# Issuing the small setup parameter loads from the SP queue instead of the Activation queue, placed around the first expert-weight ring loads

A Trainium2 kernel in raw Bass, reviewed for correctness before it was run.

## The reference

~~~python
import numpy as np
import jax
import jax.numpy as jnp
def _softmax(x, axis=-1):
    return jax.nn.softmax(x, axis=axis)
def _gelu(x):
    return jax.nn.gelu(x, approximate=True)
def _silu(x):
    return jax.nn.silu(x)
def _sigmoid(x):
    return jax.nn.sigmoid(x)
def _layernorm(x, axis=-1, eps=1e-05):
    m = jnp.mean(x, axis=axis, keepdims=True)
    v = jnp.var(x, axis=axis, keepdims=True)
    return (x - m) / jnp.sqrt(v + eps)
def _scatter_add(tgt, idx, src, axis=0):
    return tgt.at[idx].add(src)
def _segment_sum(src, seg, n):
    return jax.ops.segment_sum(src, seg, n)
kernel_name = 'mk_seq_postln_d1_jaxref_r8_17b564'
def setup_inputs(seed: int=0):
    np.random.seed(seed)
    _w = jnp.asarray
    def _L0_attn_setup():
        import jax, jax.numpy as jnp
        import numpy as np
        D_MODEL = 128
        N_HEADS = 8
        D_STATE = 64
        HEAD_DIM = 64
        EXPAND = 2
        D_INNER = N_HEADS * HEAD_DIM
        BATCH = 2
        SEQ = 512
        def _ssd_scan(X, delta, B_ssm, C_ssm, A_log):
            neg_A = -jnp.exp(A_log)
            def step(h, inp):
                X_t, d_t, B_t, C_t = inp
                dA = jnp.exp(d_t * neg_A)
                dB = d_t[..., None] * B_t[:, None, :]
                h = dA[..., None, None] * h + X_t[..., None] * dB[:, :, None, :]
                y_t = jnp.einsum('bhpn,bn->bhp', h, C_t)
                return (h, y_t)
            b, t, hh, p = X.shape
            n = B_ssm.shape[-1]
            h0 = jnp.zeros((b, hh, p, n), dtype=X.dtype)
            xs = (jnp.swapaxes(X, 0, 1), jnp.swapaxes(delta, 0, 1), jnp.swapaxes(B_ssm, 0, 1), jnp.swapaxes(C_ssm, 0, 1))
            h_last, ys = jax.lax.scan(step, h0, xs)
            return (jnp.swapaxes(ys, 0, 1), h_last)
        def _reference_tuple_inner(x, Wz, Win, Wzg, Wout, dt_bias, A_log, D_param):
            b, t, _ = x.shape
            z = x @ Wz
            ssm_in = x @ Win
            B_ssm = ssm_in[..., :D_STATE]
            C_ssm = ssm_in[..., D_STATE:2 * D_STATE]
            dt_raw = ssm_in[..., 2 * D_STATE:2 * D_STATE + N_HEADS]
            X = ssm_in[..., 2 * D_STATE + N_HEADS:].reshape(b, t, N_HEADS, HEAD_DIM)
            delta = jax.nn.softplus(dt_raw + dt_bias)
            y, h_last = _ssd_scan(X, delta, B_ssm, C_ssm, A_log)
            y = y + D_param[None, None, :, None] * X
            y_flat = y.reshape(b, t, D_INNER)
            z_gated = jax.nn.silu(z) @ Wzg
            output = y_flat * z_gated @ Wout
            return (output, h_last)
        key = jax.random.key(seed)
        ks = jax.random.split(key, 6)
        s = 0.02
        x = jax.random.normal(ks[0], (BATCH, SEQ, D_MODEL), dtype=jnp.float32)
        Wz = jax.random.normal(ks[1], (D_MODEL, D_MODEL * EXPAND), dtype=jnp.float32) * s
        Win = jax.random.normal(ks[2], (D_MODEL, 2 * D_STATE + N_HEADS + D_INNER), dtype=jnp.float32) * s
        Wzg = jax.random.normal(ks[3], (D_MODEL * EXPAND, D_INNER), dtype=jnp.float32) * s
        Wout = jax.random.normal(ks[4], (D_INNER, D_MODEL), dtype=jnp.float32) * s
        dt_bias = jnp.full((N_HEADS,), np.log(0.1), dtype=jnp.float32)
        A_log = jnp.log(jnp.arange(1, N_HEADS + 1, dtype=jnp.float32))
        D_param = jnp.ones((N_HEADS,), dtype=jnp.float32)
        return {'x': x, 'Wz': Wz, 'Win': Win, 'Wzg': Wzg, 'Wout': Wout, 'dt_bias': dt_bias, 'A_log': A_log, 'D_param': D_param}
    _L0_attn_in = _L0_attn_setup()
    def _L0_ffn_setup():
        import jax, jax.numpy as jnp
        import numpy as np
        K = 3
        TAU = 1.0
        EPS = 1e-08
        def _route_dense(z, k, tau):
            topi = jax.lax.top_k(z, k)[1]
            topv = jnp.take_along_axis(z, topi, axis=1)
            w = jax.nn.softmax(topv / (tau + EPS), axis=1)
            N, L = z.shape
            dw = jnp.zeros((N, L), z.dtype)
            dw = dw.at[jnp.arange(N)[:, None], topi].add(w)
            return dw
        def _apply_mixture(x, dw, W):
            y = jnp.zeros((x.shape[0], W.shape[1]), x.dtype)
            for e in range(W.shape[0]):
                y = y + x @ W[e].T * dw[:, e:e + 1]
            return y
        key = jax.random.key(seed)
        ks = jax.random.split(key, 8)
        B, T, D_in, H, D_out, L, d_addr = (4, 256, 128, 512, 128, 12, 64)
        def unitize(U):
            U = U - U.mean(axis=1, keepdims=True)
            return U / (jnp.linalg.norm(U, axis=1, keepdims=True) + EPS)
        x = jax.random.normal(ks[0], (B, T, D_in), jnp.float32)
        P_w = jax.random.normal(ks[1], (d_addr, D_in), jnp.float32) / np.sqrt(D_in)
        U1 = unitize(jax.random.normal(ks[2], (L, d_addr), jnp.float32))
        U2 = unitize(jax.random.normal(ks[3], (L, d_addr), jnp.float32))
        U3 = unitize(jax.random.normal(ks[4], (L, d_addr), jnp.float32))
        W1 = jax.random.normal(ks[5], (L, H, D_in), jnp.float32)
        W1 = W1 / jnp.linalg.norm(W1.reshape(L, -1), axis=1)[:, None, None]
        W2 = jax.random.normal(ks[6], (L, D_out, H), jnp.float32)
        W2 = W2 / jnp.linalg.norm(W2.reshape(L, -1), axis=1)[:, None, None]
        b2 = jax.random.normal(ks[7], (L, D_out), jnp.float32)
        b2 = b2 / jnp.linalg.norm(b2, axis=1, keepdims=True)
        return {'x': x, 'P_w': P_w, 'U1': U1, 'U2': U2, 'U3': U3, 'W1': W1, 'W2': W2, 'b2': b2}
    _L0_ffn_in = _L0_ffn_setup()
    _d = {'L0_attn_x': _L0_attn_in['x'], 'L0_attn_Wz': _L0_attn_in['Wz'], 'L0_attn_Win': _L0_attn_in['Win'], 'L0_attn_Wzg': _L0_attn_in['Wzg'], 'L0_attn_Wout': _L0_attn_in['Wout'], 'L0_attn_dt_bias': _L0_attn_in['dt_bias'], 'L0_attn_A_log': _L0_attn_in['A_log'], 'L0_attn_D_param': _L0_attn_in['D_param'], 'L0_ffn_P_w': _L0_ffn_in['P_w'], 'L0_ffn_U1': _L0_ffn_in['U1'], 'L0_ffn_U2': _L0_ffn_in['U2'], 'L0_ffn_U3': _L0_ffn_in['U3'], 'L0_ffn_W1': _L0_ffn_in['W1'], 'L0_ffn_W2': _L0_ffn_in['W2'], 'L0_ffn_b2': _L0_ffn_in['b2']}
    _x0 = _d['L0_attn_x']
    _d['L0_attn_x'] = jax.random.normal(jax.random.fold_in(jax.random.key(seed), 1), (16, 512, 128), dtype=_x0.dtype)
    del _x0
    return _d
def reference(L0_attn_x, L0_attn_Wz, L0_attn_Win, L0_attn_Wzg, L0_attn_Wout, L0_attn_dt_bias, L0_attn_A_log, L0_attn_D_param, L0_ffn_P_w, L0_ffn_U1, L0_ffn_U2, L0_ffn_U3, L0_ffn_W1, L0_ffn_W2, L0_ffn_b2):
    def _L0_attn_ref(x, Wz, Win, Wzg, Wout, dt_bias, A_log, D_param):
        import jax, jax.numpy as jnp
        import numpy as np
        D_MODEL = 128
        N_HEADS = 8
        D_STATE = 64
        HEAD_DIM = 64
        EXPAND = 2
        D_INNER = N_HEADS * HEAD_DIM
        BATCH = 2
        SEQ = 512
        def _ssd_scan(X, delta, B_ssm, C_ssm, A_log):
            neg_A = -jnp.exp(A_log)
            def step(h, inp):
                X_t, d_t, B_t, C_t = inp
                dA = jnp.exp(d_t * neg_A)
                dB = d_t[..., None] * B_t[:, None, :]
                h = dA[..., None, None] * h + X_t[..., None] * dB[:, :, None, :]
                y_t = jnp.einsum('bhpn,bn->bhp', h, C_t)
                return (h, y_t)
            b, t, hh, p = X.shape
            n = B_ssm.shape[-1]
            h0 = jnp.zeros((b, hh, p, n), dtype=X.dtype)
            xs = (jnp.swapaxes(X, 0, 1), jnp.swapaxes(delta, 0, 1), jnp.swapaxes(B_ssm, 0, 1), jnp.swapaxes(C_ssm, 0, 1))
            h_last, ys = jax.lax.scan(step, h0, xs)
            return (jnp.swapaxes(ys, 0, 1), h_last)
        def _reference_tuple_inner(x, Wz, Win, Wzg, Wout, dt_bias, A_log, D_param):
            b, t, _ = x.shape
            z = x @ Wz
            ssm_in = x @ Win
            B_ssm = ssm_in[..., :D_STATE]
            C_ssm = ssm_in[..., D_STATE:2 * D_STATE]
            dt_raw = ssm_in[..., 2 * D_STATE:2 * D_STATE + N_HEADS]
            X = ssm_in[..., 2 * D_STATE + N_HEADS:].reshape(b, t, N_HEADS, HEAD_DIM)
            delta = jax.nn.softplus(dt_raw + dt_bias)
            y, h_last = _ssd_scan(X, delta, B_ssm, C_ssm, A_log)
            y = y + D_param[None, None, :, None] * X
            y_flat = y.reshape(b, t, D_INNER)
            z_gated = jax.nn.silu(z) @ Wzg
            output = y_flat * z_gated @ Wout
            return (output, h_last)
        return _reference_tuple_inner(x, Wz, Win, Wzg, Wout, dt_bias, A_log, D_param)[0]
    def _L0_ffn_ref(x, P_w, U1, U2, U3, W1, W2, b2):
        import jax, jax.numpy as jnp
        import numpy as np
        K = 3
        TAU = 1.0
        EPS = 1e-08
        def _route_dense(z, k, tau):
            topi = jax.lax.top_k(z, k)[1]
            topv = jnp.take_along_axis(z, topi, axis=1)
            w = jax.nn.softmax(topv / (tau + EPS), axis=1)
            N, L = z.shape
            dw = jnp.zeros((N, L), z.dtype)
            dw = dw.at[jnp.arange(N)[:, None], topi].add(w)
            return dw
        def _apply_mixture(x, dw, W):
            y = jnp.zeros((x.shape[0], W.shape[1]), x.dtype)
            for e in range(W.shape[0]):
                y = y + x @ W[e].T * dw[:, e:e + 1]
            return y
        B, T, D = x.shape
        x_flat = x.reshape(B * T, D)
        x_addr = x_flat @ P_w.T
        dw1 = _route_dense(x_addr @ U1.T, K, TAU)
        dw2 = _route_dense(x_addr @ U2.T, K, TAU)
        dw3 = _route_dense(x_addr @ U3.T, K, TAU)
        h = _apply_mixture(x_flat, dw1, W1)
        h = jax.nn.gelu(h, approximate=False)
        y = _apply_mixture(h, dw2, W2)
        y = y + dw3 @ b2
        return y.reshape(B, T, -1)
    x = L0_attn_x
    x = _layernorm(x + _L0_attn_ref(x, L0_attn_Wz, L0_attn_Win, L0_attn_Wzg, L0_attn_Wout, L0_attn_dt_bias, L0_attn_A_log, L0_attn_D_param), axis=-1)
    x = _layernorm(x + _L0_ffn_ref(x, L0_ffn_P_w, L0_ffn_U1, L0_ffn_U2, L0_ffn_U3, L0_ffn_W1, L0_ffn_W2, L0_ffn_b2), axis=-1)
    return x
_drawn_inputs = setup_inputs
def setup_inputs(seed=0):
    import zlib
    import numpy as np
    out = dict(_drawn_inputs(seed))
    spreads = {'L0_attn_dt_bias': (-2.3025851249694824, 0.6), 'L0_attn_D_param': (1.0, 0.6)}
    factors = {'L0_attn_Wz': 8.0,
     'L0_attn_Win': 8.0,
     'L0_attn_Wzg': 8.0,
     'L0_attn_Wout': 8.0,
     'L0_attn_A_log': 8.0,
     'L0_ffn_U1': 8.0,
     'L0_ffn_U2': 8.0,
     'L0_ffn_W1': 8.0,
     'L0_ffn_W2': 8.0}
    for name, (base, spread) in spreads.items():
        noise = np.random.default_rng([zlib.crc32(name.encode()), seed]).standard_normal(out[name].shape)
        drawn = base * np.exp(spread * noise) if base else spread * noise
        out[name] = jnp.asarray(drawn.astype(out[name].dtype))
    for name, factor in factors.items():
        out[name] = (out[name] * factor).astype(out[name].dtype)
    return out
~~~

## The kernel before

This version passed the check below.

Parts that the change does not touch are left out, as marked.

~~~python
from contextlib import ExitStack
import numpy as np
import concourse.bass as bass
from concourse import mybir
F32 = mybir.dt.float32
F32R = mybir.dt.float32r
I32 = mybir.dt.int32
U32 = mybir.dt.uint32
ALU = mybir.AluOpType
ACT = mybir.ActivationFunctionType
AX = mybir.AxisListType
P = 128
D = 128
NB, T = 16, 512
NC = T // P
H, HD, NS = 8, 64, 64
NQ = H // 2
DI = H * HD
DZ = 2 * D
NK = DZ // P
E, TOPK = 12, 3
HID = 512
NH = HID // P
NG = E * D // T
EG = E // NG
NR = 3
B2ROW = 32
DTROW = 64
LOROW = 32
LN_EPS = 1e-5
MIX_USES = (
# ... lines 32 to 44 left out
MIX_USE = {u[0]: n for n, u in enumerate(MIX_USES)}
NX = 3
# ... lines 47 to 59 left out
def layer_program(nc, x, Wz, Win, Wzg, Wout, dt_bias, A_log, D_param, P_w, U1T, U2T, U3T, W1T, W2T, b2, out):
    ctx = ExitStack()
    with ctx:
        def sb(name, shape, dt=F32):
            return ctx.enter_context(nc.sbuf_tensor(name, shape, dt))
        w1_hi, w1_lo = sb("w1_hi", [P, E, HID], F32R), sb("w1_lo", [P, E, HID], F32R)
        w2_hi, w2_lo = sb("w2_hi", [P, NH, E * D], F32R), sb("w2_lo", [P, NH, E * D], F32R)
        wbc_hi, wbc_lo = sb("wbc_hi", [P, 2 * NS], F32R), sb("wbc_lo", [P, 2 * NS], F32R)
        wz_hi, wz_lo = sb("wz_hi", [P, DZ], F32R), sb("wz_lo", [P, DZ], F32R)
        wx_hi, wx_lo = sb("wx_hi", [P, DI], F32R), sb("wx_lo", [P, DI], F32R)
        wzg_hi, wzg_lo = sb("wzg_hi", [P, NK, DI], F32R), sb("wzg_lo", [P, NK, DI], F32R)
        wbdt = sb("wbdt", [P, P])
        wout = sb("wout", [P, NQ, D])
        router = sb("router", [P, P])
        b2_sb = sb("b2_sb", [NS, D])
        ident, upper = sb("ident", [P, P]), sb("upper", [P, P])
        strict_r = sb("strict_r", [P, P], F32R)
        pick_f, pick = sb("pick_f", [P, E]), sb("pick", [P, E], F32R)
        pairs = sb("pairs", [P, DI], F32R)
        iota_i, iota_e = sb("iota_i", [P, E], I32), sb("iota_e", [P, E])
        bias_b, neg_a, d_col = sb("bias_b", [P, H]), sb("neg_a", [P, H]), sb("d_col", [P, NQ])
        x_in = sb("x_in", [P, NC, D])
        xT = sb("xT", [P, T])
        xT_hi, xT_lo = sb("xT_hi", [P, T], F32R), sb("xT_lo", [P, T], F32R)
        BT, CT = sb("BT", [NS, T]), sb("CT", [NS, T])
        B_tok = sb("B_tok", [P, NC, NS])
        Xd = sb("Xd", [P, NC, DI])
        Ua_hi, Ua_lo = sb("Ua_hi", [P, T], F32R), sb("Ua_lo", [P, T], F32R)
        Gm = sb("Gm", [P, NC, P])
        Wt = sb("Wt", [P, 2, 2 * T])
        S = sb("S", [NS, NC - 1, DI])
        pw, ut = S[:, 0, 0:D], S[:, 0, D:2 * D]
        decb = sb("decb", [P, T])
        yt = sb("yt", [P, T])
        zg = sb("zg", [P, NQ, T])
        dt_s = sb("dt_s", [P, 6, NC * H])
        delta, a = sb("delta", [P, NC, H]), sb("a", [P, NC, H])
        a_hi, a_lo = sb("a_hi", [P, NC, H], F32R), sb("a_lo", [P, NC, H], F32R)
        ends = sb("ends", [P, (NC - 1) * H])
        total = sb("total", [NS, NC * H])
        silu = Wt[:, 0, :].rearrange("p (k t) -> p k t", k=NK)
        pairs_f = Wt[:, 1, 0:DI]
        strict = Wt[:, 0, 0:P]
        Xde = Wt[:, :, :].rearrange("p a b -> p (a b)")[:, 0:(NC - 1) * DI].rearrange("p (c n) -> p c n", c=NC - 1)
        rows = sb("rows", [P, T])
        rows_s = sb("rows_s", [P, T], F32R)
        fbuf = sb("fbuf", [P, 4, T])
        x1 = fbuf[:, 0, :].rearrange("p (c d) -> p c d", c=NC)
        x1T = fbuf[:, 1, :]
        acc = sb("acc", [P, NC, D])
        acc_odd = sb("acc_odd", [P, D])
        wide = [fbuf[:, 2, :], fbuf[:, 3, :]]
        sp_hi, sp_lo = sb("sp_hi", [P, NH, T], F32R), sb("sp_lo", [P, NH, T], F32R)
        lg = fbuf[:, 3, 0:NC * NR * E].rearrange("p (g e) -> p g e", e=E)
        mx = fbuf[:, 3, NC * NR * E:NC * NR * (E + 8)].rearrange("p (g e) -> p g e", e=8)
        ix = sb("ix", [P, NC * NR, 8], U32)
        hot = fbuf[:, 2, 0:TOPK * NC * NR * E].rearrange("p (k g e) -> p k g e", k=TOPK, g=NC * NR)
        ssum, srec = sb("ssum", [P, NC * NR]), sb("srec", [P, NC * NR])
        dw2_new, dw2 = sb("dw2_new", [P, NC, E]), sb("dw2", [P, NC, E])
        dwpad = sb("dwpad", [P, NC, DTROW])
        st6, mv, nrm = sb("st6", [P, NC, 6]), sb("mv", [P, NC, 2]), sb("nrm", [P, 6, NC])
        xb = [ctx.enter_context(nc.psum_tensor(f"mix_bank{n}", [P, T], F32)) for n in range(NX)]
        hb = [ctx.enter_context(nc.psum_tensor(f"exp_bank{n}", [P, T], F32)) for n in range(NH)]
        rb = ctx.enter_context(nc.psum_tensor("row_bank", [P, T], F32))
        prods = {}
        def product(name, n, step=1):
            prods[name] = Product(ctx.enter_context(nc.semaphore(name)), name, n, step)
        for name, n in dict(
            ps_xT=1, xT=1, xT_lo=1, ps_dtB=1, dt_raw=1, dt_v=15, dt_s=2, dt_q=1, a_split=1, ps_BC=1, BC=1,
            ps_z=NK, tanh=NK, silu=NK, silu_hi=NK, silu_lo=NK, ps_X=NC, Xd=NC, ps_zg=NQ, zg=NQ,
            ps_G=1, Gm=1, ps_cum=1, cumexp=1, cum_hi=1, cum_lo=1, ps_ends=1, ends=1, Xde=NC - 1,
            ps_st=NC - 1, state=NC - 1, st_tmp=NC - 2, ps_decb=NQ, decb=NQ, Ua=2 * NQ, Ua_lo=2 * NQ, ps_seg=2 * NQ, segexp=2 * NQ,
            W=2 * NQ, ps_inter=NQ, inter=NQ, ps_XT=NQ, skip=NQ, ps_intra=NQ, y=NQ, gated=NQ, ps_out=1, v=1,
            ln1_v=7, ln1_s=2, x1=1, ps_x1T=1, x1T=1, ps_lg=1, lg=1, rt_v=8, rt_s=1, dw=1, ps_dwT=1, dwT=1, dw_hi=1,
            dw_lo=1, ps_row=E, xw=E, xw_hi=E, xw_lo=E, ps_h=E - 1, ps_h_full=NH, gelu=NH, gelu_hi=NH, gelu_lo=NH // 2, gelu_lo_v=NH // 2, ps_b2=1, acc=1,
            ps_y=NC * NG, comb=NC * (E + 1), ln2_v=7, ln2_s=2, o=1,
        ).items():
            product(name, n)
        product("x_in", 1, 16)
        product("stored", 1, 16)
        sems = {n: ctx.enter_context(nc.semaphore("set_" + n)) for n in
                ("mix_w", "win", "wbdt", "small", "decay_par", "ring0", "ring1", "ring2", "ring3", "w_hi", "w_lo0", "w_lo1", "masks", "cast", "chain", "alog", "ps_r", "router", "pad")}
        waited = {}
        def wait(eng, name, b, k=None):
            p = prods[name]
            v = b.off * p.n * p.step + (p.n if k is None else k) * p.step
            seen = waited.setdefault(id(eng), {})
            if (b.reg is None and v <= 0) or seen.get(name, -10**9) >= v:
                return
            seen[name] = v
            eng.wait_ge(p.sem, v if b.reg is None else b.reg * (p.n * p.step) + v)
        def alone(eng):
            eng.nop(nofuse=True)
        def sig(name, ins):
            p = prods[name]
            p.done += 1
            ins.then_inc(p.sem, p.step)
        def link(eng, name, b, ins, count):
            count[0] += 1
            sig(name, ins)
            wait(eng, name, b, count[0])
        def mm3(ps, pairs, start=True, stop=True, before=lambda j: None):
            last = None
            n = len(pairs)
            for j, (s_hi, s_lo, m_hi, m_lo) in enumerate(pairs):
                before(j)
                nc.tensor.matmul(ps, s_hi, m_hi, start=start and j == 0, stop=False)
                nc.tensor.matmul(ps, s_hi, m_lo, start=False, stop=False)
                last = nc.tensor.matmul(ps, s_lo, m_hi, start=False, stop=stop and j == n - 1)
            return last
        def mix_bank(b, use):
            n = MIX_USE[use]
            if n >= NX:
                before, owner = n - NX, b
            else:
                before, owner = max(m for m in range(len(MIX_USES)) if m % NX == n), b.prev()
            _, reader, k = MIX_USES[before]
            wait(nc.tensor, reader, owner, k)
            return xb[n % NX]
        def bank_of(use):
            return xb[MIX_USE[use] % NX]
        tok = lambda c: slice(c * P, (c + 1) * P)
        PE, DVE, AC, PO, SP = nc.tensor, nc.vector, nc.scalar, nc.gpsimd, nc.sync
        NW = 2 * E
        RING = 4
        mix_stage = Xd[:, :, :].rearrange("p c n -> p (c n)")
        st_win, st_wz = mix_stage[:, 0:648], mix_stage[:, 648:904]
        st_wzg = mix_stage[:, 904:904 + NK * DI].rearrange("p (k n) -> p k n", k=NK)
        def w_tile(k):
            if k < E:
                return W1T[:, k, :], w1_hi[:, k, :], w1_lo[:, k, :]
            kc, g = divmod(k - E, NG)
            cols = slice(g * T, (g + 1) * T)
            return W2T[kc * P:(kc + 1) * P, cols], w2_hi[:, kc, cols], w2_lo[:, kc, cols]
        def setup(eng):
            if eng is SP:
                SP.dma_start(x_in[:, :, :], x[0].rearrange("(c p) d -> p c d", p=P)).then_inc(prods["x_in"].sem, 16)
                SP.dma_start(st_win, Win[:, :]).then_inc(sems["win"], 16)
                SP.dma_start(st_wz, Wz[:, :]).then_inc(sems["mix_w"], 16)
                SP.dma_start(st_wzg, Wzg.rearrange("(k p) n -> p k n", p=P)).then_inc(sems["mix_w"], 16)
                for k in range(NW):
                    if k >= RING:
                        SP.wait_ge(sems["w_hi"], k - RING + 1)
                        SP.wait_ge(sems[f"w_lo{k % 2}"], (k - RING) // 2 + 1)
                        SP.wait_ge(sems[f"ring{k % RING}"], 16 * (k // RING))
                    SP.dma_start(fbuf[:, k % RING, :], w_tile(k)[0]).then_inc(sems[f"ring{k % RING}"], 16)
            if eng is PO:
                PO.memset(wbdt[:, :], 0.0).then_inc(sems["pad"], 1)
                PO.memset(ut, 0.0).then_inc(sems["pad"], 1)
                for m, v in ((ident[:, :], 0.0), (upper[:, :], 1.0), (strict, 1.0)):
                    PO.memset(m, v).then_inc(sems["masks"], 1)
                PO.memset(pick_f[:, :], 0.0).then_inc(sems["masks"], 1)
                PO.memset(pairs_f, 0.0).then_inc(sems["masks"], 1)
                PO.memset(dwpad[:, :, :], 0.0).then_inc(sems["masks"], 1)
                PO.memset(decb[:, 0:P], 0.0).then_inc(sems["masks"], 1)
                PO.iota(iota_i[:, :], pattern=[[1, E]], base=0, channel_multiplier=0).then_inc(sems["masks"], 1)
                PO.wait_ge(sems["masks"], 8)
                PO.affine_select(out=ident[:, :], in_=ident[:, :], compare_op=ALU.not_equal, fill=1.0, base=0,
                                 pattern=[[-1, P]], channel_multiplier=1).then_inc(sems["masks"], 1)
                PO.affine_select(out=upper[:, :], in_=upper[:, :], compare_op=ALU.is_ge, fill=0.0, base=0,
                                 pattern=[[1, P]], channel_multiplier=-1).then_inc(sems["masks"], 1)
                PO.affine_select(out=strict, in_=strict, compare_op=ALU.is_gt, fill=0.0, base=0,
                                 pattern=[[-1, P]], channel_multiplier=1).then_inc(sems["masks"], 1)
                PO.affine_select(out=pick_f[:, :], in_=pick_f[:, :], compare_op=ALU.not_equal, fill=1.0, base=0,
                                 pattern=[[-1, E]], channel_multiplier=1).then_inc(sems["masks"], 1)
                PO.affine_select(out=pairs_f, in_=pairs_f, compare_op=ALU.not_equal, fill=1.0, base=-DTROW,
                                 pattern=[[-1, H], [0, HD]], channel_multiplier=1).then_inc(sems["masks"], 1)
                PO.wait_ge(sems["masks"], 13)
                PO.affine_select(out=pick_f[:, :], in_=pick_f[:, :], compare_op=ALU.not_equal, fill=1.0, base=-LOROW,
                                 pattern=[[-1, E]], channel_multiplier=1).then_inc(sems["masks"], 1)
                PO.affine_select(out=pairs_f, in_=pairs_f, compare_op=ALU.not_equal, fill=1.0, base=-DTROW - LOROW,
                                 pattern=[[-1, H], [0, HD]], channel_multiplier=1).then_inc(sems["masks"], 1)
                PO.wait_ge(sems["decay_par"], 32)
                PO.wait_ge(sems["chain"], 4)
            if eng is DVE:
                DVE.wait_ge(sems["win"], 16)
                DVE.wait_ge(sems["pad"], 1)
                DVE.tensor_copy(wbdt[:, 0:NS], st_win[:, 0:NS]).then_inc(sems["wbdt"], 1)
                DVE.tensor_copy(wbdt[:, NS:NS + H], st_win[:, 2 * NS:2 * NS + H]).then_inc(sems["wbdt"], 1)
                win_parts = ((st_win[:, 0:2 * NS], wbc_hi[:, :], wbc_lo[:, :]), (st_win[:, 2 * NS + H:], wx_hi[:, :], wx_lo[:, :]))
                z_parts = ((st_wz, wz_hi[:, :], wz_lo[:, :]), (st_wzg, wzg_hi[:, :, :], wzg_lo[:, :, :]))
                for n, parts in enumerate((win_parts, z_parts)):
                    if n == 1:
                        DVE.wait_ge(sems["mix_w"], 32)
                        DVE.tensor_scalar(st_wzg, st_wzg, 0.5, None, ALU.mult).then_inc(sems["chain"], 1)
                        DVE.wait_ge(sems["chain"], 2)
                    for src, hi, _ in parts:
                        last = DVE.tensor_copy(hi, src)
                    last.then_inc(sems["chain"], 1)
                    DVE.wait_ge(sems["chain"], 1 + 2 * n)
                    for src, hi, lo in parts:
                        DVE.tensor_tensor(lo, src, hi.bitcast(F32), ALU.subtract).then_inc(sems["cast"], 1)
                DVE.wait_ge(sems["masks"], 15)
                DVE.tensor_copy(strict_r[:, :], strict).then_inc(sems["cast"], 1)
                DVE.tensor_copy(pick[:, :], pick_f[:, :]).then_inc(sems["cast"], 1)
                DVE.tensor_copy(pairs[:, :], pairs_f).then_inc(sems["cast"], 1)
                DVE.tensor_copy(iota_e[:, :], iota_i[:, :]).then_inc(sems["cast"], 1)
                for c in range(NC):
                    DVE.tensor_copy(rows_s[:, tok(c)], decb[:, 0:P]).then_inc(sems["cast"], 1)
                DVE.wait_ge(sems["cast"], 8 + NC)
            if eng is AC:
                AC.dma_start(bias_b[:, :], dt_bias.partition_broadcast(P)).then_inc(sems["decay_par"], 16)
                AC.dma_start(neg_a[:, :], A_log.partition_broadcast(P)).then_inc(sems["decay_par"], 16)
                for j in range(2):
                    AC.dma_start(d_col[j * HD:(j + 1) * HD, :],
                                 D_param.rearrange("(q j) -> j q", j=2)[j, :].partition_broadcast(HD),
                                 allow_slow_non_contiguous=True).then_inc(sems["small"], 16)
                AC.dma_start(wout[:, :, :], Wout.rearrange("(q p) n -> p q n", p=P)).then_inc(sems["small"], 16)
                AC.dma_start(pw, P_w[:, :]).then_inc(sems["small"], 16)
                AC.wait_ge(sems["pad"], 2)
                for r, u in enumerate((U1T, U2T, U3T)):
                    AC.dma_start(ut[:, r * E:(r + 1) * E], u[:, :]).then_inc(sems["small"], 16)
                AC.dma_start(b2_sb[B2ROW:B2ROW + E, :], b2[:, :]).then_inc(sems["small"], 16)
            if eng is PE:
                PE.wait_ge(sems["masks"], 15)
        def neg_a_ready(eng):
            if eng is AC:
                AC.wait_ge(sems["decay_par"], 32)
                AC.activation(neg_a[:, :], neg_a[:, :], ACT.Exp).then_inc(sems["alog"], 1)
            if eng is DVE:
                DVE.wait_ge(sems["alog"], 1)
                DVE.tensor_scalar(neg_a[:, :], neg_a[:, :], -1.0, None, ALU.mult).then_inc(sems["chain"], 1)
        def router_product(eng):
            if eng is PE:
                PE.wait_ge(sems["small"], 16 * 8)
                PE.wait_ge(sems["pad"], 2)
                PE.matmul(rb[:, 0:P], pw, ut, start=True, stop=True).then_inc(sems["ps_r"], 1)
            if eng is DVE:
                DVE.wait_ge(sems["ps_r"], 1)
                DVE.tensor_copy(router[:, :], rb[:, 0:P]).then_inc(sems["router"], 1)
        def split_expert_weights(eng, ks):
            for k in ks:
                _, hi, lo = w_tile(k)
                if eng is AC:
                    AC.wait_ge(sems[f"ring{k % RING}"], 16 * (k // RING + 1))
                    AC.copy(hi, fbuf[:, k % RING, :]).then_inc(sems["w_hi"], 1)
                if eng is (PO, DVE)[k % 2]:
                    eng.wait_ge(sems["w_hi"], k + 1)
                    eng.tensor_tensor(lo, fbuf[:, k % RING, :], hi.bitcast(F32), ALU.subtract).then_inc(sems[f"w_lo{k % 2}"], 1)
        def expert_weights_ready(eng):
            if eng in (PE, DVE, AC):
                eng.wait_ge(sems["w_lo0"], NW // 2)
                eng.wait_ge(sems["w_lo1"], NW // 2)
                eng.wait_ge(sems["w_hi"], NW)
            if eng is PE:
                eng.wait_ge(sems["router"], 1)
        def mix_x(eng, b):
            if eng is PE:
                wait(PE, "x_in", b)
                ps = mix_bank(b, "xT")
                for c in range(NC):
                    last = PE.transpose(ps[:, tok(c)], x_in[:, c, :], ident[:, :])
                sig("ps_xT", last)
            if eng is AC:
                wait(AC, "ps_xT", b)
                wait(AC, "ps_XT", b.prev())
                AC.copy(xT_hi[:, :], bank_of("xT")[:, :])
                sig("xT", AC.copy(xT[:, :], bank_of("xT")[:, :]))
            if eng is DVE:
                wait(DVE, "xT", b)
                wait(DVE, "ps_XT", b.prev())
                sig("xT_lo", DVE.tensor_tensor(xT_lo[:, :], xT[:, :], xT_hi[:, :].bitcast(F32), ALU.subtract))
        def mix_dt(eng, b):
            if eng is PE:
                wait(PE, "xT", b)
                ps = mix_bank(b, "dtB")
                for c in range(NC):
                    last = PE.matmul(ps[:, tok(c)], xT[:, tok(c)], wbdt[:, :], start=True, stop=True)
                sig("ps_dtB", last)
            ps = bank_of("dtB")[:, :].rearrange("p (c n) -> p c n", c=NC)
            e, u, den, one, m, q = (dt_s[:, n, :] for n in range(6))
            flat = delta[:, :, :].rearrange("p c h -> p (c h)")
            if eng is AC:
                wait(AC, "ps_dtB", b)
                wait(AC, "ps_st", b.prev())
                AC.copy(B_tok[:, :, :], ps[:, :, 0:NS])
                wait(AC, "Xd", b.prev())
                sig("dt_raw", AC.copy(delta[:, :, :], ps[:, :, NS:NS + H]))
                wait(AC, "dt_v", b, 4)
                sig("dt_s", AC.activation(e, e, ACT.Exp))
                wait(AC, "dt_v", b, 5)
                sig("dt_s", AC.activation(m, u, ACT.Ln))
            if eng is DVE:
                wait(DVE, "dt_v", b, 8)
                sig("dt_q", DVE.reciprocal(q, den))
            if eng is PO:
                n = [0]
                def step(ins):
                    link(PO, "dt_v", b, ins, n)
                    alone(PO)
                wait(PO, "dt_raw", b)
                step(PO.tensor_tensor(delta[:, :, :], delta[:, :, :], bias_b[:, :].unsqueeze(1).to_broadcast([P, NC, H]),
                                      ALU.add))
                step(PO.tensor_scalar(e, flat, 0.0, None, ALU.min))
                step(PO.tensor_scalar(flat, flat, 0.0, None, ALU.max))
                step(PO.tensor_tensor(e, e, flat, ALU.subtract))
                wait(PO, "dt_s", b, 1)
                alone(PO)
                step(PO.tensor_scalar(u, e, 1.0, None, ALU.add))
                step(PO.tensor_scalar(den, u, -1.0, None, ALU.add))
                step(PO.tensor_scalar(one, den, 0.0, None, ALU.is_equal))
                step(PO.tensor_tensor(den, den, one, ALU.add))
                wait(PO, "dt_q", b)
                step(PO.tensor_tensor(q, q, e, ALU.mult))
                wait(PO, "dt_s", b, 2)
                step(PO.tensor_tensor(q, q, m, ALU.mult))
                step(PO.tensor_tensor(one, one, e, ALU.mult))
                step(PO.tensor_tensor(q, q, one, ALU.add))
                step(PO.tensor_tensor(flat, flat, q, ALU.add))
                wait(PO, "ps_ends", b.prev())
                wait(PO, "Ua", b.prev())
                wait(PO, "Ua_lo", b.prev())
                step(PO.tensor_tensor(a[:, :, :], delta[:, :, :], neg_a[:, :].unsqueeze(1).to_broadcast([P, NC, H]), ALU.mult))
                step(PO.tensor_copy(a_hi[:, :, :], a[:, :, :]))
                sig("a_split", PO.tensor_tensor(a_lo[:, :, :], a[:, :, :], a_hi[:, :, :].bitcast(F32), ALU.subtract))
        def mix_bc(eng, b):
            if eng is PE:
                wait(PE, "xT_lo", b)
                ps = mix_bank(b, "BC")
                sig("ps_BC", mm3(ps[:, :], [(wbc_hi[:, :], wbc_lo[:, :], xT_hi[:, :], xT_lo[:, :])]))
            if eng is AC:
                wait(AC, "ps_BC", b)
                wait(AC, "ps_G", b.prev())
                wait(AC, "ps_inter", b.prev())
                AC.copy(BT[:, :], bank_of("BC")[0:NS, :])
                sig("BC", AC.copy(CT[:, :], bank_of("BC")[NS:2 * NS, :]))
        def mix_load_next(eng, b):
            if eng is SP:
                wait(SP, "ps_xT", b)
                wait(SP, "x1", b)
                sig("x_in", SP.dma_start(x_in[:, :, :], x_rows(Batch(b.reg, b.off + 1))))
        def x_rows(b):
            return x[b.index()].rearrange("(c p) d -> p c d", p=P) if b.reg is None else \
                x[bass.ds(b.index(), 1), :, :].rearrange("o (c p) d -> p (o c) d", p=P)
        def out_rows(b):
            return out[b.index()].rearrange("(c p) d -> p c d", p=P) if b.reg is None else \
                out[bass.ds(b.index(), 1), :, :].rearrange("o (c p) d -> p (o c) d", p=P)
        def mix_z(eng, b):
            for k in range(NK):
                if eng is PE:
                    wait(PE, "xT_lo", b)
                    ps = mix_bank(b, f"z{k}")
                    w = slice(k * P, (k + 1) * P)
                    sig("ps_z", mm3(ps[:, :], [(wz_hi[:, w], wz_lo[:, w], xT_hi[:, :], xT_lo[:, :])]))
                if eng is AC:
                    wait(AC, "ps_z", b, k + 1)
                    wait(AC, "ps_intra", b.prev())
                    sig("tanh", AC.activation(silu[:, k, :], bank_of(f"z{k}")[:, :], ACT.Tanh, scale=0.5))
                if eng is DVE:
                    wait(DVE, "tanh", b, k + 1)
                    sig("silu", DVE.scalar_tensor_tensor(silu[:, k, :], silu[:, k, :], 1.0, bank_of(f"z{k}")[:, :],
                                                         ALU.add, ALU.mult))
        def mix_silu_split(eng, b):
# ... lines 413 to 421 left out
        def mix_X(eng, b, cs):
            for c in cs:
# ... lines 424 to 426 left out
                if eng is DVE:
# ... lines 428 to 430 left out
                    sig("Xd", DVE.tensor_tensor(
                        Xd[:, c, :].rearrange("p (h n) -> p h n", h=H),
                        bank_of(f"X{c}")[:, :].rearrange("p (h n) -> p h n", h=H),
                        delta[:, c, :].unsqueeze(2).to_broadcast([P, H, HD]), ALU.mult))
        def mix_zg(eng, b):
            for q in range(NQ):
# ... lines 437 to 446 left out
        def mix_scores(eng, b):
            if eng is PE:
                wait(PE, "BC", b)
                ps = mix_bank(b, "G")
                for c in range(NC):
                    last = PE.matmul(ps[:, tok(c)], BT[:, tok(c)], CT[:, tok(c)], start=True, stop=True)
                sig("ps_G", last)
                wait(PE, "a_split", b)
                ps = mix_bank(b, "cum")
                for c in range(1, NC):
                    last = PE.matmul(ps[DTROW:DTROW + H, tok(c - 1)], a[:, c, :], upper[:, :], start=True, stop=True)
                sig("ps_cum", last)
                ps = mix_bank(b, "ends")
                for part, first in ((a_hi, True), (a_lo, False)):
                    PE.matmul(ps[:, 0:(NC - 1) * H], strict_r[:, :], part[:, 0:NC - 1, :].rearrange("p c h -> p (c h)"),
                              start=first, stop=not first)
                sig("ps_ends", PE.matmul(ps[0:NS, 64:64 + NC * H], upper[:, P - 1:P].to_broadcast([P, NS]), a[:, :, :].rearrange("p c h -> p (c h)"),
                                         start=True, stop=True))
            R = slice(DTROW, DTROW + H)
            cols = (NC - 1) * P
# ... lines 467 to 486 left out
            if eng is PO:
                for c in range(NC - 1):
# ... lines 489 to 491 left out
                    sig("Xde", PO.tensor_tensor(
                        Xde[:, c, :].rearrange("p (h n) -> p h n", h=H), Xd[:, c, :].rearrange("p (h n) -> p h n", h=H),
                        ends[:, c * H:(c + 1) * H].unsqueeze(2).to_broadcast([P, H, HD]), ALU.mult))
        def mix_states(eng, b):
            for c in range(NC - 1):
                if eng is PE:
                    wait(PE, "Xde", b, c + 1)
                    ps = mix_bank(b, f"st{c}")
                    sig("ps_st", PE.matmul(ps[0:NS, :], B_tok[:, c, :], Xde[:, c, :], start=True, stop=True))
                if eng is DVE:
                    wait(DVE, "ps_st", b, c + 1)
# ... lines 503 to 505 left out
                    else:
                        wait(DVE, "state", b, c)
                        sig("st_tmp", DVE.tensor_tensor(
                            S[:, c, :].rearrange("p (h n) -> p h n", h=H),
                            S[:, c - 1, :].rearrange("p (h n) -> p h n", h=H),
                            total[:, c * H:(c + 1) * H].unsqueeze(2).to_broadcast([NS, H, HD]), ALU.mult))
                        wait(DVE, "st_tmp", b, c)
                        sig("state", DVE.tensor_tensor(S[:, c, :], S[:, c, :], bank_of(f"st{c}")[0:NS, :], ALU.add))
        def mix_mask(eng, b, u, both=PO):
            HF = NC // 2
# ... lines 516 to 525 left out
        def mix_decay(eng, b, u, lo_on=PO):
            q, f = divmod(u, 2)
            HF = NC // 2
            cs = slice(f * HF, (f + 1) * HF)
            half = slice(f * T, (f + 1) * T)
            if eng is PE:
                wait(PE, "Ua", b, u + 1)
                wait(PE, "Ua_lo", b, u + 1)
                ps = mix_bank(b, f"seg{u}")
                PE.matmul(ps[:, :], strict_r[:, :], Ua_hi[:, :], start=True, stop=False)
                sig("ps_seg", PE.matmul(ps[:, :], strict_r[:, :], Ua_lo[:, :], start=False, stop=True))
            if u + 1 < 2 * NQ:
                mix_mask(eng, b, u + 1, lo_on)
# ... lines 539 to 548 left out
        def mix_skip(eng, b, q):
            R = slice(DTROW, DTROW + LOROW + H)
            cols = (NC - 1) * P
            if eng is PE:
                wait(PE, "cum_lo", b)
                ps = mix_bank(b, f"decb{q}")
                sig("ps_decb", PE.matmul(ps[:, 0:cols], pairs[R, q * P:(q + 1) * P], rows_s[R, 0:cols], start=True, stop=True))
                wait(PE, "state", b)
                ps = mix_bank(b, f"inter{q}")
                for c in range(1, NC):
                    last = PE.matmul(ps[:, tok(c)], S[:, c - 1, q * P:(q + 1) * P], CT[:, tok(c)], start=True, stop=True)
                sig("ps_inter", last)
                ps = mix_bank(b, f"XT{q}")
# ... lines 562 to 567 left out
            if eng is DVE:
# ... lines 569 to 573 left out
                wait(DVE, "gated", b if q else b.prev(), q if q else None)
                sig("skip", DVE.scalar_tensor_tensor(yt[:, :], bank_of(f"XT{q}")[:, :], d_col[:, q:q + 1], decb[:, :],
                                                     ALU.mult, ALU.add))
        def mix_intra(eng, b, q):
            if eng is PE:
                wait(PE, "W", b, 2 * q + 2)
                ps = mix_bank(b, f"intra{q}")
                for c in range(NC):
                    for j in range(2):
                        h = 2 * q + j
                        at = (c * 2 + j) * P
                        last = PE.matmul(ps[j * HD:(j + 1) * HD, tok(c)], Xd[:, c, h * HD:(h + 1) * HD],
                                         Wt[:, q % 2, at:at + P], start=True, stop=True)
                sig("ps_intra", last)
            if eng is DVE:
# ... lines 589 to 594 left out
        def mix_out(eng, b):
            if eng is PE:
                wait(PE, "gated", b)
                ps = mix_bank(b, "out")
                for c in range(NC):
                    for q in range(NQ):
                        last = PE.matmul(ps[:, tok(c)], zg[:, q, tok(c)], wout[:, q, :], start=(q == 0), stop=(q == NQ - 1))
                sig("ps_out", last)
            if eng is DVE:
# ... lines 604 to 655 left out
        def route_logits(eng, b):
            if eng is PE:
                wait(PE, "x1T", b)
                for c in range(NC):
                    last = PE.matmul(rb[:, tok(c)], x1T[:, tok(c)], router[:, :], start=True, stop=True)
                sig("ps_lg", last)
            if eng is AC:
# ... lines 663 to 668 left out
        def route_weights(eng, b):
            NGR = NC * NR
            wide3 = [P, NGR, E]
            if eng is DVE:
# ... lines 673 to 698 left out
                rv = srec[:, :].rearrange("p (c r) -> p c r", c=NC)
                for r, dst in ((0, dwpad[:, :, 0:E]), (1, dw2_new[:, :, :]), (2, dwpad[:, :, B2ROW:B2ROW + E])):
                    last = DVE.tensor_tensor(dst, lv[:, :, r, :], rv[:, :, r:r + 1].to_broadcast([P, NC, E]), ALU.mult)
                sig("dwr", last)
# ... lines 703 to 727 left out
        def expert_row(eng, b, e):
            if eng is PE:
# ... lines 730 to 734 left out
                sel = pick[0:LOROW + E, e:e + 1].to_broadcast([LOROW + E, P])
                sig("ps_row", PE.matmul(rb[:, :], sel, rows_s[0:LOROW + E, :], start=True, stop=True))
            if eng is DVE:
                wait(DVE, "ps_row", b, e + 1)
# ... lines 739 to 792 left out
        def expert_b2(eng, b):
            R = slice(B2ROW, B2ROW + E)
            if eng is PE:
                wait(PE, "xw", b)
                for c in range(NC):
                    last = PE.matmul(rb[:, tok(c)], rows[R, tok(c)], b2_sb[R, :], start=True, stop=True)
                sig("ps_b2", last)
            if eng is DVE:
# ... lines 801 to 844 left out
        def store(eng, b):
            if eng is SP:
                wait(SP, "o", b)
                sig("stored", SP.dma_start(out_rows(b), acc[:, :, :]))
        def experts(eng, b, es, ahead):
            for e in es:
# ... lines 851 to 853 left out
                expert_in(eng, b, e)
        def body(eng, b, front_next, norm_before=True):
            p, nxt = b.prev(), Batch(b.reg, b.off + 1)
            ahead = [4]
# ... lines 858 to 976 left out
        def program(eng):
            waited[id(eng)] = {}
            setup(eng)
            mixer_alone(eng, Batch(None, 0))
            body(eng, Batch(None, 1), True, norm_before=False)
            waited[id(eng)] = {}
            with eng.Fori(2, NB - 1) as i:
                body(eng, Batch(i, 0), True)
            waited[id(eng)] = {}
            body(eng, Batch(None, NB - 1), False)
            mixture_alone(eng, Batch(None, NB - 1))
            if eng is SP:
                wait(SP, "stored", Batch(None, NB - 1))
        product("dwr", 1)
        block = ctx.enter_context(nc.Block())
        @block.sync
        def _(eng):
            program(SP)
        @block.tensor
        def _(eng):
# ... lines 997 to 1009 left out
def kernel(L0_attn_x, L0_attn_Wz, L0_attn_Win, L0_attn_Wzg, L0_attn_Wout, L0_attn_dt_bias, L0_attn_A_log,
# ... lines 1011 to 1015 left out
    arrays = dict(
        x=lay(L0_attn_x), Wz=lay(L0_attn_Wz), Win=lay(L0_attn_Win), Wzg=lay(L0_attn_Wzg), Wout=lay(L0_attn_Wout),
        dt_bias=lay(L0_attn_dt_bias), A_log=lay(L0_attn_A_log), D_param=lay(L0_attn_D_param), P_w=lay(L0_ffn_P_w),
        U1T=lay(np.asarray(L0_ffn_U1).T), U2T=lay(np.asarray(L0_ffn_U2).T), U3T=lay(np.asarray(L0_ffn_U3).T),
        W1T=lay(np.asarray(L0_ffn_W1).transpose(2, 0, 1)),
        W2T=lay(w2.transpose(2, 0, 1).reshape(w2.shape[2], -1)),
        b2=lay(L0_ffn_b2),
    )
    nc = bacc.Bacc("TRN2", target_bir_lowering=False, num_devices=1)
    aps = [nc.dram_tensor("in_" + k, v.shape, mybir.dt.from_np(v.dtype), kind="ExternalInput").ap() for k, v in arrays.items()]
    res = nc.dram_tensor("result", (NB, T, D), F32, kind="ExternalOutput").ap()
# ... lines 1027 to 1030 left out
~~~

## The change

The change frees the Activation engine from issuing setup DMAs, so that it no longer has its own `pad` wait for the Pool memsets before its first copies and activations. The two decay parameters are loaded by SP straight after the mixer weights. The eight remaining small loads follow once the first four expert-weight tiles fill the ring, before SP would have to wait for a ring slot. The semaphores and their totals stay as they were, so consumers need no edits.

~~~diff
--- before.py
+++ after.py
@@ -196,9 +196,22 @@
                 SP.dma_start(x_in[:, :, :], x[0].rearrange("(c p) d -> p c d", p=P)).then_inc(prods["x_in"].sem, 16)
                 SP.dma_start(st_win, Win[:, :]).then_inc(sems["win"], 16)
                 SP.dma_start(st_wz, Wz[:, :]).then_inc(sems["mix_w"], 16)
                 SP.dma_start(st_wzg, Wzg.rearrange("(k p) n -> p k n", p=P)).then_inc(sems["mix_w"], 16)
+                SP.dma_start(bias_b[:, :], dt_bias.partition_broadcast(P)).then_inc(sems["decay_par"], 16)
+                SP.dma_start(neg_a[:, :], A_log.partition_broadcast(P)).then_inc(sems["decay_par"], 16)
                 for k in range(NW):
+                    if k == RING:
+                        for j in range(2):
+                            SP.dma_start(d_col[j * HD:(j + 1) * HD, :],
+                                         D_param.rearrange("(q j) -> j q", j=2)[j, :].partition_broadcast(HD),
+                                         allow_slow_non_contiguous=True).then_inc(sems["small"], 16)
+                        SP.dma_start(wout[:, :, :], Wout.rearrange("(q p) n -> p q n", p=P)).then_inc(sems["small"], 16)
+                        SP.dma_start(pw, P_w[:, :]).then_inc(sems["small"], 16)
+                        SP.wait_ge(sems["pad"], 2)
+                        for r, u in enumerate((U1T, U2T, U3T)):
+                            SP.dma_start(ut[:, r * E:(r + 1) * E], u[:, :]).then_inc(sems["small"], 16)
+                        SP.dma_start(b2_sb[B2ROW:B2ROW + E, :], b2[:, :]).then_inc(sems["small"], 16)
                     if k >= RING:
                         SP.wait_ge(sems["w_hi"], k - RING + 1)
                         SP.wait_ge(sems[f"w_lo{k % 2}"], (k - RING) // 2 + 1)
                         SP.wait_ge(sems[f"ring{k % RING}"], 16 * (k // RING))
@@ -256,21 +269,8 @@
                 DVE.tensor_copy(iota_e[:, :], iota_i[:, :]).then_inc(sems["cast"], 1)
                 for c in range(NC):
                     DVE.tensor_copy(rows_s[:, tok(c)], decb[:, 0:P]).then_inc(sems["cast"], 1)
                 DVE.wait_ge(sems["cast"], 8 + NC)
-            if eng is AC:
-                AC.dma_start(bias_b[:, :], dt_bias.partition_broadcast(P)).then_inc(sems["decay_par"], 16)
-                AC.dma_start(neg_a[:, :], A_log.partition_broadcast(P)).then_inc(sems["decay_par"], 16)
-                for j in range(2):
-                    AC.dma_start(d_col[j * HD:(j + 1) * HD, :],
-                                 D_param.rearrange("(q j) -> j q", j=2)[j, :].partition_broadcast(HD),
-                                 allow_slow_non_contiguous=True).then_inc(sems["small"], 16)
-                AC.dma_start(wout[:, :, :], Wout.rearrange("(q p) n -> p q n", p=P)).then_inc(sems["small"], 16)
-                AC.dma_start(pw, P_w[:, :]).then_inc(sems["small"], 16)
-                AC.wait_ge(sems["pad"], 2)
-                for r, u in enumerate((U1T, U2T, U3T)):
-                    AC.dma_start(ut[:, r * E:(r + 1) * E], u[:, :]).then_inc(sems["small"], 16)
-                AC.dma_start(b2_sb[B2ROW:B2ROW + E, :], b2[:, :]).then_inc(sems["small"], 16)
             if eng is PE:
                 PE.wait_ge(sems["masks"], 15)
         def neg_a_ready(eng):
             if eng is AC:
~~~

## The check

The check is the build for the chip, then a run in the instruction-level simulator with its race detector on. The run must end, and the outputs must be finite and agree with the reference within bounds. The ways it can end:

A. it passes
B. a data race: two accesses to the same memory (SBUF, PSUM or DRAM) that nothing orders, a PSUM bank conflict among them
C. a semaphore race: a wait that different increments can meet, or an increment or clear that is not ordered with a wait and can change what the wait sees
D. deadlock or hang: instructions wait on each other for ever, whether the build finds the cycle, the simulator stops, or the run times out
E. NaN or inf turns up in an output or on the way
F. wrong values: finite, but they differ from the reference by more than the check allows
G. a read of memory that was never written or still holds another tile's data, or an access out of bounds
H. the build refuses the kernel: no space, an operand or instruction that the hardware rules do not allow, or a check of the builder such as low-precision accumulation
I. the chip stops the program with an error

## The review, before the run

The change moves ten DMAs between two hardware-DGE issuers and drops AC's `wait_ge(sems["pad"], 2)`. It could break a semaphore count, create a cycle through SP, or remove an ordering that AC supplied by accident.

**Counts.** `decay_par` gets two increments of 16. PO and AC both wait for 32, the full total. `small` gets 2 (`d_col`) + 1 (`wout`) + 1 (`pw`) + 3 (`ut`) + 1 (`b2_sb`) = 8, and PE waits for `16 * 8`. `RING` is 4 and `NW` is 24, so `if k == RING` runs exactly once. Every visible wait on these two semaphores asks for the full sum, so completion order does not matter. The DMA page of the Trainium skill says only the full count proves that data landed, and these waits satisfy that.

**Deadlock.** This is the most tempting suspicion, because SP blocks on the weight ring.
- The new block sits before `SP.wait_ge(sems["w_hi"], k - RING + 1)` in trip k=4. Trips 0 to 3 have no waits.
- The only wait ahead of the last small load is `SP.wait_ge(sems["pad"], 2)`. It is met by PO's first two memsets, which follow no PO wait.
- PE's wait for 128 on `small` therefore never depends on AC's copies or on a free ring slot.
- SP then needs `w_hi` ≥ 1, which AC gives after `ring0` reaches 16. Tile 0 was issued before the block.
- `decay_par` is issued before the loop. PO's setup wait for it, and for `chain` 4 through AC's Exp and DVE's negation, has no path back to SP.

**The `ut` overlay.** PO zeroes `ut`, and SP waits for `pad` 2 before loading the three column ranges into it. PE waits for both `small` 128 and `pad` 2 before `PE.matmul(rb[:, 0:P], pw, ut, ...)`. The zeroed columns that no DMA writes are thus ordered too. `pw` and `ut` alias `S[:, 0, 0:2 * D]`. DVE waits for `ps_r` in `router_product`, so its later state writes come after the matmul's read.

**Ordering lost on AC.** `pad` covered only `wbdt` and `ut`, and no AC code shown touches either.
- `wbdt`: DVE waits for `pad` 1 before copying into it and signals `wbdt`. PE's ordering for it runs through DVE.
- AC's tanh writes `silu`, which overlays `strict`. It waits for `ps_z`, whose matmul waits for `xT_lo` from DVE. DVE gets there only after `masks` 15 and its own `cast` wait in setup.
- AC's first work reads `fbuf` behind `ring` waits, `neg_a` behind `decay_par` 32, or PSUM behind `ps_xT`.

**Other destinations.** `bias_b`, `neg_a`, `d_col`, `wout` and `b2_sb` have no earlier writer in the code shown. The two `d_col` loads hit disjoint partition halves. Sharing the SP queue orders none of these loads, and none needs ordering, since no two overlap. `fbuf` slot reuse keeps its three waits unchanged.

**Completion for readers.** An AC-issued DMA gave AC no knowledge of completion, so moving the issuer removes no such edge. `wout`, `b2_sb` and `d_col` rely on PE's `small` wait, then on `ps_r` for DVE, as before.

**Legality.** These are plain same-dtype copies, which SP may issue as well as ACT. The Trainium skill's DMA page treats both as HWDGE over the same engines. `allow_slow_non_contiguous=True` is carried over. `d_col` has only 4 elements per partition, so descriptor counts are tiny. Shapes and numerics are unchanged.

**Least trusted place.** The body of `mixer_alone` is not shown. The first reads of `wout`, `d_col` and `S` must follow `router_product` there. The small loads now land later than before. The earlier version passed the race detector with the same waits, though, and those waits encode the order independently of timing.

Chances: A 94%, B 2%, C 1%, D 1%, E 0.3%, F 0.4%, G 0.6%, H 0.5%, I 0.2%.

Forecast: A

## The result

The version passed the check.

## Which parts matter

Each of these was run through the same check:

- the change without its part at lines 200 to 201 (from `for k in range(NW):`) of the kernel before: deadlocked ("DeadlockException: Deadlock detected! / simulate(): machine quiescent with 51 timeline(s) still parked — deadlock: /   core 0 I-202: parked on DeviceAcquire { device: Engine { engine: PE, component: WAIT_STAGE }, role: OTHER, parts: DeviceParts { mask: 65535, mode: 0 } }")
- the change without its part at lines 260 to 272 (from `if eng is AC:`) of the kernel before: failed with a data race ("RaceCondition: Single-core race (core 0) / WRITE(bias_b) without proper synchronization with prior op WRITE(bias_b) that updates set_decay_par to 16, but this WRITE only waited on set_decay_par >= 0. Both are SDMA packets (numbered per (queue, engine) ring, over the whole run, in the order their producers registered them): prior is packets on HWDGE queue of Activation (qActDynamicHW) engines 0,1,2,3,4,5,6,7,8,9,10,11,12,13,14,15 (#0 on engine 0); current is packets on HWDGE queue of SP (qSPDynamicHW) engines 0,1,2,3,4,5,6,7,8,9,10,11,12,13,14,15 (#4 on e")

## Why

The change holds because it moves a complete set of loads from one issuer to another. Every wait shown on `decay_par` and `small` asks for the full total, and SP issues the loads before any wait whose release depends on them.

**Both halves are needed.** Two runs with a part left out show this.
- Without the SP insertions, but with the AC block removed, nothing in the code shown loads the parameters. `decay_par` and `small` then receive no increments, while PO and AC wait for `decay_par` 32 and PE waits for `small` `16 * 8`. That run deadlocked, with 51 timelines parked. The quoted line names the PE's wait stage, not the semaphore behind it.
- With the SP insertions and the AC block kept, both queues write `bias_b`. The race detector reported that the SP write "only waited on set_decay_par >= 0". It marks the SP packet as #4. This fits the fifth SP load in code order, after `x_in`, `st_win`, `st_wz` and `st_wzg`.

**Counts.** `decay_par` gets 2 × 16 = 32. `small` gets 2 + 1 + 1 + 3 + 1 = 8 loads, or 128. `if k == RING` holds once in the 24 trips. A doubled or missing load would upset these totals.

**Position against the ring.** In code order, SP issues the two `decay_par` loads, then ring tiles 0 to 3 with no wait. Next come the eight small loads, and only then `SP.wait_ge(sems[f"w_lo{k % 2}"], (k - RING) // 2 + 1)`, which is `w_lo0` ≥ 1 at k=4. PO raises `w_lo0` in `split_expert_weights`. `program` calls `setup(eng)` first, so PO must already have passed `PO.wait_ge(sems["decay_par"], 32)`.

If the `decay_par` loads stood after that ring wait, SP would wait at k=4 for PO, and PO in setup would wait for loads that SP had not issued. The code shows this cycle; it was not run. Whether the small loads would close a cycle from the same place depends on where `router_product` and the splits are called, and it was not run either.

**The zeroed router columns.** `PO.memset(ut, 0.0)` must finish before the three loads into `ut`. `SP.wait_ge(sems["pad"], 2)` moved with those loads, so the order is kept. The wait cannot block for ever, because PO's two `pad` memsets have no wait before them. Leaving it behind on AC would leave a memset and a DMA to the same bytes with nothing to order them (not run). PE waits for `small` 128 and `pad` 2 before it reads `pw` and `ut`.

**What AC lost.** AC used to pass `pad` 2 in setup. `pad` covers `wbdt` and `ut`. The `ut` loads now leave from SP behind their own `pad` wait, and `wbdt` is filled by DVE and read by PE. AC's use of `neg_a` keeps its own wait for `decay_par` 32.

**Not settled.** Neither run isolates the position of the small loads or the moved `pad` wait. No timing is shown, so nothing says whether freeing AC made the kernel faster.

## On a chip

The two hardware-DGE issuers feed the same 16 DMA engines and promise no completion order, according to the Trainium skill's page "DMA: Bandwidth & Descriptors"; the waits for full totals in the code do not need one. Whether the move shortens setup on a chip rests on nothing shown.

## The review in hindsight

The forecast was right. The deciding step was the deadlock trace. It placed the small loads before the first ring wait at trip k=4, and it noted that the `decay_par` loads come before the loop, so PO's setup wait has "no path back to SP". The counts of 2 loads against `decay_par` 32 and 8 loads against `16 * 8` closed the semaphore question for the waits shown.

One point could have been stronger. The review said `decay_par` was safe where it stands, but did not say what that position protects against. SP's first `w_lo0` wait needs PO, which is behind the `decay_par` wait in setup, so a position after that wait would hang the kernel by the printed code (not run). The printed code proves such a cycle for the decay loads; for the small loads it depends on calls in lines left out.

## What to carry to other kernels

When DMAs move from one issuing engine to another, check that the old issue sites are gone as well as that the new ones exist: here the missing additions gave a deadlock, and the missing removal gave a write-write race between two queues. Move any wait that guards a DMA's destination along with the DMA. In the new issuer's program, list each wait that precedes the moved load and check that no engine needs that load before it can satisfy the wait. Sum the increments again and compare them with the full totals the consumers wait for.
